# A change to a kernel

A Trainium2 kernel in raw Bass. Each change is traced through the code before it is run; then its result is given, and at the end why.

## The inputs

From the reference program:

~~~python
kernel_name = 'mk_decoder_preln_d2_seqx_r8_11ed19'
~~~

The reference program's inputs, by name, type and shape:

~~~text
x: float32 [8, 256, 128]
ctx_1024: float32 [8, 256, 128]
L0_attn_Wp: float32 [128, 384]
L0_attn_bp: float32 [384]
L0_attn_Wu: float32 [128, 128]
L0_attn_bu: float32 [128]
L0_attn_Wo: float32 [128, 128]
L0_attn_bo: float32 [128]
L0_xattn_igate_kernel: float32 [384, 4]
L0_xattn_igate_bias: float32 [4]
L0_xattn_fgate_kernel: float32 [384, 4]
L0_xattn_fgate_bias: float32 [4]
L0_xattn_rms_scale: float32 [32]
L0_ffn_waff: float32 [8, 128]
L0_ffn_W1: float32 [8, 128, 512]
L0_ffn_b1: float32 [8, 512]
L0_ffn_W2: float32 [8, 512, 128]
L0_ffn_b2: float32 [8, 128]
L0_ffn_affinity_threshold: float32 []
L1_attn_Wg: float32 [128, 128]
L1_attn_bg: float32 [128]
L1_attn_Wv: float32 [128, 128]
L1_attn_bv: float32 [128]
L1_attn_Wd: float32 [128, 128]
L1_attn_bd: float32 [128]
L1_xattn_wq: float32 [128, 128]
L1_xattn_wk: float32 [128, 128]
L1_xattn_wv: float32 [128, 128]
L1_xattn_wo: float32 [128, 128]
L1_ffn_w12: float32 [8, 512, 128]
L1_ffn_w3: float32 [8, 128, 256]
L1_ffn_gate_w: float32 [8, 128]
~~~

## The kernel

This version passes the check below. Parts that the changes do not touch are left out, as marked.

~~~python
from contextlib import ExitStack
import numpy as np
import concourse.bass as bass
from concourse import mybir
F32 = mybir.dt.float32
BF16 = mybir.dt.bfloat16
I32 = mybir.dt.int32
ALU = mybir.AluOpType
ACT = mybir.ActivationFunctionType
AX = mybir.AxisListType
B, S, D = 8, 256, 128
P = 128
T = B * S // P
C = 4
CT = T // C
# ... lines 16 to 37 left out
COLS = {}
C_SLOTS = T + E - 1
C_GROUPS = -(-C_SLOTS // CT)
C_ZERO = C_SLOTS * P
TOP = 2
PARTS = (range(0, T - 2 * CT), range(T - 2 * CT, T - CT), range(T - CT, T))
SLOT_DELAY = 2
F_SLOTS = [TOP * len(part) + E - 1 for part in PARTS]
F_GROUPS = [-(-n // CT) for n in F_SLOTS]
FIRST_SLOT = [sum(F_SLOTS[:p]) for p in range(len(PARTS) + 1)]
FIRST_GROUP = [sum(F_GROUPS[:p]) for p in range(len(PARTS) + 1)]
MAX_SLOTS = max([C_SLOTS] + F_SLOTS)
def _pack_columns():
    at = 0
    for name, width in (("bw", 1), ("bk", 1), ("bu", 1), ("bg", 1), ("bv", 1), ("bd", 1), ("b1", E * FK),
                        ("gq", 8), ("gk", 8), ("gv", 8), ("gbias", 1), ("thr", 1), ("rms", HD), ("bo", D),
                        ("waffT", E), ("gateT", E), ("b2", D), ("prio", E), ("one_row", 1), ("half", 2)):
        COLS[name] = (at, width)
        at += width
    return at
NCOLS = _pack_columns()
CONST = {"ident": (0, P), "neg_ji": (P, P), "neg_ij": (2 * P, P), "before": (3 * P, 2 * S), "after": (3 * P + 2 * S, 2 * S),
         "earlier": (3 * P + 4 * S, P), "tile_sizes": (4 * P + 4 * S, T),
         "slot": (4 * P + 4 * S + T, MAX_SLOTS), "spare": (4 * P + 4 * S + T + MAX_SLOTS, T)}
NCONST = CONST["spare"][0] + T
def build(nc, x, ctx_in, ctxT_in, small_in, const_in, wp_in, wu_in, wo_in, w1_in, w2_in, lw_in, aw_in, sel_in, w12_in, w3_in, out):
    es = ExitStack()
    with es:
        def sb(name, shape, dt=F32):
            return es.enter_context(nc.sbuf_tensor(name, shape, dt))
        def sem(name):
            return es.enter_context(nc.semaphore(name))
        X = sb("X", [P, T, D])
        XN = sb("XN", [P, T, D])
        XNT = [sb(f"XNT{i}", [P, T * P]) for i in range(2)]
        small = sb("small", [P, NCOLS])
        const = sb("const", [P, NCONST])
        ctxT = sb("ctxT", [P, T * P])
        ones = sb("ones", [P, P])
# ... lines 77 to 82 stand in the diff
        lw = sb("lw", [P, 3 * D])
        aw = sb("aw", [P, 2 * QG * OW + 2 * D])
        awq = aw[:, 0:QG * OW].rearrange("p (g m) -> p g m", m=OW)
        awk = aw[:, QG * OW:2 * QG * OW].rearrange("p (g m) -> p g m", m=OW)
        awv = aw[:, 2 * QG * OW:2 * QG * OW + D]
        awo = aw[:, 2 * QG * OW + D:]
        stats = sb("stats", [P, T, 6])
        mv = sb("mv", [P, T, 2])
        vareps = sb("vareps", [P, T])
        rstd = sb("rstd", [P, T])
        neg_mean = sb("neg_mean", [P, T])
        offset = sb("offset", [P, T])
        power = sb("power", [P, 2])
        scan_room = sb("scan_room", [P, 5, 2 * CW])
        gate, tnh, decay, drive, state = (scan_room[:, i, :].rearrange("p (n c) -> p n c", n=2) for i in range(5))
        zpad = sb("zpad", [P, 2, 68 * B])
        gkv = sb("gkv", [P, 8])
        sel_room = sb("sel_room", [P, R * P])
        sel = sel_room[0:3 * R, 0:R * P // 2].bitcast(BF16).rearrange("p (r m) -> p r m", m=P)
        gp = sb("gp", [3 * R, S], BF16)
        g_part = sb("g_part", [R, S], BF16)
        g_i = sb("g_i", [R, S])
        g_f = sb("g_f", [R, S])
        g_n = sb("g_n", [R, S])
        g_l = sb("g_l", [R, S])
        g_e = sb("g_e", [R, S])
        g_cs = sb("g_cs", [R, S])
        g_b = sb("g_b", [R, S])
        g_g = sb("g_g", [R, S])
        g_m = sb("g_m", [R, S])
        bT = sb("bT", [P, 2, 2, R])
        v_room = sb("v_room", [P, 2 * NP * (AD + 1) + OW])
        vaug = v_room[:, 0:T * NH * (HD + 1)].rearrange("p (t h d) -> p t h d", t=T, h=NH)
        score_room = sb("score_room", [P, RING * 3 * CUT])
        cT = score_room[:, 0:2 * NH * CUT].rearrange("p (n c) -> p n c", n=2 * NH)
        hn = sb("hn", [P, 2 * NH])
        hr = sb("hr", [P, 2 * NH])
        hh = sb("hh", [P, 2 * NH, HD])
        hq = sb("hq", [P, 2 * NH, HD])
# ... lines 122 to 207 left out
        psum = es.enter_context(nc.psum_tensor("bank", [P, 8 * 512], F32))
        ps = [psum[:, i * 512:(i + 1) * 512] for i in range(8)]
# ... lines 210 to 255 left out
        a_scan = sem("a_scan")
        a_out = sem("a_out")
        a_add = sem("a_add")
        a_bias = sem("a_bias")
        pool_const = sem("pool_const")
        b_gates = sem("b_gates")
        b_pad = sem("b_pad")
        b_exp = sem("b_exp")
        b_dve = sem("b_dve")
        b_turn = sem("b_turn")
        b_turned = sem("b_turned")
        b_sc = sem("b_sc")
        b_dec = sem("b_dec")
        b_ct = sem("b_ct")
        b_pv = sem("b_pv")
        b_ov = sem("b_ov")
        b_ot = sem("b_ot")
        b_num = sem("b_num")
        c_sq = sem("c_sq")
        c_gb = sem("c_gb")
        c_num = sem("c_num")
        c_wn = sem("c_wn")
        c_wsum = sem("c_wsum")
        c_wsq = sem("c_wsq")
        c_sum = sem("c_sum")
        c_mean = sem("c_mean")
        c_z = sem("c_z")
        c_sig = sem("c_sig")
        c_oh = sem("c_oh")
        c_turn = sem("c_turn")
        c_turned = sem("c_turned")
        c_row = sem("c_row")
        c_cnt = sem("c_cnt")
        c_nd = sem("c_nd")
        c_g0 = sem("c_g0")
        c_g0c = sem("c_g0c")
        c_base = sem("c_base")
        c_badd = sem("c_badd")
        c_zero = sem("c_zero")
        c_totals = sem("c_totals")
# ... lines 296 to 301 stand in the diff
        c_w = sem("c_w")
        c_h = sem("c_h")
        c_act = sem("c_act")
        c_y = sem("c_y")
        c_yc = sem("c_yc")
        slot_stored = [sem(f"slot_stored{g}") for g in range(max([C_GROUPS] + F_GROUPS))]
        token_back = [sem(f"token_back{c}") for c in range(C)]
        c_acc = sem("c_acc")
        d_proj = sem("d_proj")
        d_xn = sem("d_xn")
        d_act = sem("d_act")
        d_scan = sem("d_scan")
        d_turn = sem("d_turn")
        d_add = sem("d_add")
        e_fill = sem("e_fill")
        e_kv = sem("e_kv")
        e_kvc = sem("e_kvc")
        e_kvd = sem("e_kvd")
        e_va = sem("e_va")
        e_kt = sem("e_kt")
        e_ktc = sem("e_ktc")
        e_q = sem("e_q")
        e_qc = sem("e_qc")
        e_turn = sem("e_turn")
        e_turned = sem("e_turned")
        e_i = sem("e_i")
        e_max = sem("e_max")
        e_j = sem("e_j")
        e_p = sem("e_p")
        e_causal = sem("e_causal")
        e_rec = sem("e_rec")
        e_read = sem("e_read")
        e_o = sem("e_o")
        e_od = [sem(f"e_od{i}") for i in range(2)]
        e_ot = [sem(f"e_ot{i}") for i in range(2)]
        e_add = sem("e_add")
        s_w12 = sem("s_w12")
        s_w3 = sem("s_w3")
        f_zero = sem("f_zero")
        f_top = sem("f_top")
# ... lines 342 to 382 left out
        AT_T, AT_J, AT_PV, AT_GROUP = 2, 5, 6, 7
        AT_OUT, AT_Y = 13, 14
        AT_STATS, AT_NORM, AT_XT, AT_GATE = AT_Y + 1, AT_Y + 2, AT_Y + 3, AT_Y + 4
        AT_TOP, AT_PLACE, AT_SEND = AT_Y + 5, AT_Y + 6, AT_Y + 7
# ... lines 387 to 391 left out
        def part_at(step, offset):
            for h, part in enumerate(PARTS):
                if batch_at(step, offset) == part.stop * P // S - 1:
                    return h
            return None
        def slots_at(step, behind=0):
# ... lines 398 to 423 left out
        for step in range(LAST):
            for kind, which in (("t", slot_at(step, AT_T)), ("pv", slot_at(step, AT_PV)), ("group", slot_at(step, AT_GROUP)),
                                ("out", batch_at(step, AT_OUT)), ("y", batch_at(step, AT_Y)), ("norm", chunk_at(step, AT_XT)),
                                ("gate", chunk_at(step, AT_GATE)), ("route", part_at(step, AT_PLACE)), ("slots", turn_at(step))):
                if which is not None:
                    fills.append((kind, which))
        fill_of = {f: n for n, f in enumerate(fills)}
        by_dve = ("t", "group", "y", "gate", "route")
        def fill_bank(f):
            return ps[6 + f % 2]
        def read_count(f):
            mine = fills[f][0] in by_dve
            return sum((kind in by_dve) == mine for kind, _ in fills[:f + 1])
        def wait_read(eng, f):
            eng.wait_ge(e_read if fills[f][0] in by_dve else e_turned, read_count(f))
        block = es.enter_context(nc.Block())
        @block.sync
        def _(sp):
            def load_x(k, tiles):
                sp.dma_start(X[:, tiles, :], x.rearrange("(t p) d -> p t d", p=P)[:, tiles, :]).then_inc(s_x[k], 16)
            load_x(0, slice(0, CT))
            sp.dma_start(const[:, 0:P], const_in[:, 0:P]).then_inc(s_ident, 16)
            sp.dma_start(wp[:], wp_in).then_inc(s_wa, 16)
            sp.dma_start(wu[:], wu_in).then_inc(s_wa, 16)
            load_x(1, slice(CT, T))
            sp.dma_start(wo[:], wo_in).then_inc(s_wa, 16)
            sp.dma_start(const[:, P:], const_in[:, P:]).then_inc(s_const, 16)
            sp.dma_start(ctxT[:], ctxT_in).then_inc(s_ctxT, 16)
            sp.dma_start(aw[:], aw_in).then_inc(s_aw, 16)
            sp.dma_start(sel_room[0:3 * R, 0:R * P // 2], sel_in).then_inc(s_sel, 16)
            for h in range(NH):
                sp.dma_start(vaug[:, :, h, 0:HD],
                             ctx_in.rearrange("(t p) (h d) -> p t h d", p=P, h=NH)[:, :, h, :]).then_inc(s_ctx, 16)
            sp.dma_start(w1, w1_in).then_inc(s_w1, 16)
            sp.dma_start(w2, w2_in).then_inc(s_w2, 16)
            sp.wait_ge(pool_const, 1)
            sp.dma_start(xg_d[0:C_SLOTS * P].rearrange("(t p) d -> p t d", p=P), zero_row.unsqueeze(1).to_broadcast([P, C_SLOTS, P])).then_inc(c_zero, 16)
            sp.dma_start(y_d[C_ZERO:C_ZERO + P], zero_row).then_inc(c_zero, 16)
            for h in range(len(PARTS)):
                sp.dma_start(f_xg_d[h].rearrange("(t p) d -> p t d", p=P), zero_row.unsqueeze(1).to_broadcast([P, F_SLOTS[h], P])).then_inc(f_zero, 16)
            sp.dma_start(lw[:], lw_in).then_inc(s_lw, 16)
            def group_rows(g):
                return g * CT, min((g + 1) * CT, C_SLOTS)
# ... lines 467 to 473 stand in the diff
            sp.wait_ge(e_kvd, 16 * B)
            for b in range(B):
                sp.dma_start(Va[:, b * 2 * NA:(b + 1) * 2 * NA, 0:AD], problems(v_d[b])).then_inc(e_va, 16)
            for g in range(C_GROUPS):
                t0, t1 = group_rows(g)
                sp.wait_ge(c_yc, g + 1)
                sp.dma_start(y_d[t0 * P:t1 * P].rearrange("(t p) d -> p t d", p=P),
                             yg[:, g % C, 0:(t1 - t0) * P].rearrange("p (t d) -> p t d", d=D)).then_inc(slot_stored[g], 16)
            sp.wait_ge(d_add, C)
            sp.dma_start(w12, w12_in).then_inc(s_w12, 16)
            sp.wait_ge(e_kt, 4 * C)
            sp.dma_start(w3, w3_in).then_inc(s_w3, 16)
            def load_slots(h):
                sp.wait_ge(f_sent[h], 16 * TOP * len(PARTS[h]))
                if h == 0:
                    sp.wait_ge(e_j, SETS // 2 + 1)
                else:
                    sp.wait_ge(e_j, SETS)
                    sp.wait_ge(e_turn, fill_of["slots", (h - 1, F_GROUPS[h - 1] - 1)] + 1)
                for g in range(F_GROUPS[h]):
                    t0, t1 = group_tiles(h, g)
                    sp.dma_start(slot_rows_of(h, g), f_xg_d[h][t0 * P:t1 * P].rearrange("(t p) d -> p t d", p=P)).then_inc(slot_load[g], 16)
            for b in range(B):
                if b == B - 1:
                    load_slots(0)
                sp.wait_ge(e_o, NA // OG * (b + 1))
                sp.dma_start(problems(o_d[2 * b:2 * b + 2]), Os[:, b % 2]).then_inc(e_od[b % 2], 16)
                sp.wait_ge(e_od[b % 2], 16 * (b // 2 + 1))
                if b >= 2:
                    sp.wait_ge(e_turn, fill_of["out", b - 2] + 1)
                sp.dma_start(Otm[:, b % 2], o_d[2 * b:2 * b + 2].rearrange("i p d -> p i d")).then_inc(e_ot[b % 2], 16)
            for n in range(FIRST_GROUP[-1]):
                if n + 2 in FIRST_GROUP[1:-1]:
                    load_slots(FIRST_GROUP.index(n + 2))
                h, g = part_and_group(n)
                t0, t1 = group_tiles(h, g)
                sp.wait_ge(f_yc, n + 1)
                sp.dma_start(f_y_d[h][t0 * P:t1 * P].rearrange("(t p) d -> p t d", p=P),
                             f_yg[:, n % 4, 0:(t1 - t0) * P].rearrange("p (t d) -> p t d", d=D)).then_inc(slot_stored[g], 16)
            rows = out.rearrange("(t p) d -> p t d", p=P)
            for c in range(C):
                sp.wait_ge(f_acc, c + 1)
                sp.dma_start(rows[:, c * CT:(c + 1) * CT, :], X[:, c * CT:(c + 1) * CT, :]).then_inc(s_out, 16)
            sp.wait_ge(s_out, 16 * C)
        @block.gpsimd
        def _(pool):
            pool.memset(ones[:], 1.0)
            pool.memset(power[:, 0:1], -0.5)
            pool.memset(power[:, 1:2], 0.5).then_inc(pool_seq, 1)
            pool.memset(zpad[:], 0.0)
# ... lines 524 to 529 stand in the diff
            def rstd_of(c):
                ln_count[0] += 1
                pool.wait_ge(var_ready, ln_count[0])
                t0, t1 = c * CT, (c + 1) * CT
                pool.tensor_tensor(rstd[:, t0:t1], vareps[:, t0:t1], power[:, 0:1].to_broadcast([P, CT]), ALU.pow).then_inc(rstd_ready, 1)
            pool.wait_ge(pool_seq, 1)
            pool.wait_ge(s_small, 16)
            pow_count = [0]
            def scale_and_offset(c):
                ln_count[0] += 1
                pow_count[0] += 1
                pool.wait_ge(var_ready, ln_count[0])
                t0, t1 = c * CT, (c + 1) * CT
                pool.tensor_tensor(rstd[:, t0:t1], vareps[:, t0:t1], power[:, 0:1].to_broadcast([P, CT]), ALU.pow).then_inc(a_pow, 1)
                pool.wait_ge(a_pow, pow_count[0])
                pool.tensor_tensor(offset[:, t0:t1], neg_mean[:, t0:t1], rstd[:, t0:t1], ALU.mult).then_inc(rstd_ready, 1)
            for c in range(C):
                scale_and_offset(c)
            for c in range(C):
                pool.wait_ge(xn_ready, c + 1)
                if c < 2:
                    pool.wait_ge(s_x[c], 16)
                ch = X[:, c * CT:(c + 1) * CT, :]
                pool.tensor_tensor(ch, ch, col("bo").unsqueeze(1).to_broadcast([P, CT, D]), ALU.add).then_inc(a_bias, 1)
            pool.tensor_tensor(gkv[:], col("gk"), col("gv"), ALU.add).then_inc(pool_seq, 1)
            pool.wait_ge(pool_seq, 2)
            for n, g in enumerate((col("gq"), gkv[:])):
                z = zpad[:, n, :].rearrange("p (b s) -> p b s", s=68)
                for k in range(2):
                    last = pool.tensor_copy(z[:, :, 32 * k:32 * k + 4],
                                            g[:, 4 * k:4 * k + 4].unsqueeze(1).to_broadcast([P, B, 4]))
            last.then_inc(b_pad, 1)
            for c in range(C):
                scale_and_offset(c)
            pool.wait_ge(c_wsum, 1)
            pool.tensor_tensor(wn[:], wsum[:], power[:, 1:2].to_broadcast([P, E]), ALU.pow)
            for b in range(B):
                if chunk_behind(b + 1) is not None:
                    rstd_of(chunk_behind(b + 1))
                pool.wait_ge(pow_asked, b + 1)
                pool.tensor_tensor(hv[:], hv2[:], power[:, 0:1].to_broadcast([P, 2 * NH]), ALU.pow).then_inc(pow_done, 1)
            for c in range(EARLY, C):
                rstd_of(c)
            pool.wait_ge(c_sq, T)
            pool.tensor_tensor(xnm[:], xsq[:], power[:, 1:2].to_broadcast([P, T]), ALU.pow).then_inc(pow_done, 1)
            pool.wait_ge(c_zero, 32)
# ... lines 576 to 582 stand in the diff
                pool.wait_ge(slot_stored[g], 16)
            def fetch_tokens(c, which):
                for t in which:
                    t += c * CT
                    pool.indirect_dma_start(out=XN[:, t, :], out_offset=None, in_=y_d,
                                            in_offset=bass.IndirectOffsetOnAxis(ap=from_row[:, t:t + 1], axis=0)).then_inc(token_back[c], 16)
            fetch_tokens(0, range(CT))
            for c in range(C):
                if c + 1 < C:
                    fetch_tokens(c + 1, range(CT - 1))
                if c < 2:
                    rstd_of(c)
                else:
                    scale_and_offset(c)
                if c + 1 < C:
                    fetch_tokens(c + 1, range(CT - 1, CT))
            for c in range(C):
                rstd_of(c)
            for step in range(LAST):
                v = set_at(step, AT_J)
                if v is not None:
                    pool.wait_ge(e_p, v + 1)
                    for n in problems_of(v):
                        cells = pT[:, v % RING, n % 3, :].rearrange("p (a c) -> p a c", c=P)[:, 0::2, :]
                        last = pool.affine_select(cells, cells, [[0, 2], [1, P]], ALU.is_ge, 0.0, base=0, channel_multiplier=-1)
                    last.then_inc(e_causal, 1)
                c = chunk_at(step, AT_STATS)
                if c is not None:
                    rstd_of(c)
                for i in range(T):
                    h = part_at(step, AT_SEND + i)
                    if h is not None and i < len(PARTS[h]):
                        if i == 0:
                            pool.wait_ge(f_zero, 16 * len(PARTS))
                            pool.wait_ge(f_sorted, h + 1)
                        t = PARTS[h].start + i
                        for j in range(TOP):
                            pool.indirect_dma_start(out=f_xg_d[h], out_offset=bass.IndirectOffsetOnAxis(ap=f_rows[:, j, t:t + 1], axis=0),
                                                    in_=XN[:, t, :], in_offset=None).then_inc(f_sent[h], 16)
            for h, part in enumerate(PARTS):
                for g in range(F_GROUPS[h]):
                    pool.wait_ge(slot_stored[g], 16 * loads_of(h, g))
                for t in part:
                    for j in range(TOP):
                        pool.indirect_dma_start(out=f_back_rows[:, j, t, :], out_offset=None, in_=f_y_d[h],
                                                in_offset=bass.IndirectOffsetOnAxis(ap=f_rows[:, j, t:t + 1], axis=0)).then_inc(token_back[t // CT], 16)
        @block.scalar
        def _(act):
# ... lines 631 to 639 left out
            def apply_norm(c):
                ln_applied[0] += 1
                act.wait_ge(rstd_ready, ln_applied[0])
                for t in range(c * CT, (c + 1) * CT):
                    last = act.activation(XN[:, t, :], X[:, t, :], ACT.Identity, bias=offset[:, t:t + 1], scale=rstd[:, t:t + 1])
# ... lines 645 to 707 left out
            def next_layer(c):
                cp(c)
                for t in range(c * CT, (c + 1) * CT):
                    act.activation(sqj[:], XN[:, t, :], ACT.Square, accum_out=xsq[:, t:t + 1]).then_inc(c_sq, 1)
# ... lines 712 to 755 left out
            def spread(bank, c, q):
                return (bank[:].rearrange("p (g m t) -> p m t g", g=4, t=NA),
                        slice(BC * NA // OG * c, BC * NA // OG * (c + 1)), slice(4 * q, 4 * q + 4))
            def copy_keys(k):
                c, q = divmod(k, 4)
                act.wait_ge(e_kt, k + 1)
                src, _, parts = spread(ps[6 + k % 2], c, q)
# ... lines 763 to 767 left out
            def d_apply(c):
                act.wait_ge(rstd_ready, D_AT[3, c] + 1)
                act.wait_ge(c_acc, c + 1)
                for t in range(c * CT, (c + 1) * CT):
                    last = act.activation(XN[:, t, :], X[:, t, :], ACT.Identity, bias=offset[:, t:t + 1], scale=rstd[:, t:t + 1])
# ... lines 773 to 800 left out
            for step in range(LAST):
                v = set_at(step, AT_J)
# ... lines 803 to 809 left out
                if m is not None:
# ... lines 811 to 814 left out
                    act.activation(OV[:, m % 2, :], fill_bank(f)[:, 0:S], ACT.Copy).then_inc(e_turned, 1)
                b = batch_at(step, AT_OUT)
                if b is not None:
# ... lines 818 to 821 left out
                    act.activation(OT[:, b % 2, :], fill_bank(f)[:, 0:2 * P], ACT.Copy).then_inc(e_turned, 1)
                c = chunk_at(step, AT_XT)
                if c is not None:
                    f = fill_of["norm", c]
                    act.wait_ge(e_turn, f + 1)
                    act.activation(XNT[0][:, c * CW:(c + 1) * CW], fill_bank(f)[:], ACT.Copy).then_inc(e_turned, 1)
                turn = turn_at(step)
                if turn is not None:
                    f = fill_of["slots", turn]
                    n = FIRST_GROUP[turn[0]] + turn[1]
                    t0, t1 = group_tiles(*turn)
                    w = (t1 - t0) * P
                    act.wait_ge(e_turn, f + 1)
                    if n == 0:
                        act.wait_ge(e_j, SETS)
                    if n >= 2:
                        h, g = part_and_group(n - 2)
                        act.wait_ge(f_h, FIRST_SLOT[h] + group_tiles(h, g)[1])
                    act.activation(f_xgT[:, n % 2, 0:w], fill_bank(f)[:, 0:w], ACT.Copy).then_inc(e_turned, 1)
                h = part_at(step, AT_TOP)
                if h is not None:
                    part = slice(PARTS[h].start, PARTS[h].stop)
                    act.wait_ge(f_d, h + 1)
                    act.activation(f_e[:, part], f_z[:, part], ACT.Exp).then_inc(f_ex, 1)
                slot = slots_at(step)
                if slot is not None:
                    n = FIRST_SLOT[slot[0]] + slot[1]
                    act.wait_ge(f_h, n + 1)
                    if n >= 2:
                        act.wait_ge(f_mul, n - 1)
                    act.activation(f_hS[:, n % 2, 0:GH, :], ps[n % 2][:, 0:GH * P].rearrange("p (k c) -> p k c", k=GH),
                                   ACT.Silu).then_inc(f_silu, 1)
        @block.tensor
        def _(pe):
            ln_count = [0]
            def turn_xn(c):
                n = ln_count[0]
                pe.wait_ge(xn_ready, n + 1)
                if n >= 2:
                    pe.wait_ge(xnt_ready, n - 1)
                for i in range(CT):
                    last = pe.transpose(ps[n % 2][:, i * P:(i + 1) * P], XN[:, c * CT + i, :], ident)
# ... lines 864 to 869 stand in the diff
                if n >= 1:
                    pe.wait_ge(xnt_ready, n)
                for i in range(CT):
                    last = pe.transpose(A_TURN[:, i * P:(i + 1) * P], XN[:, c * CT + i, :], ident)
                last.then_inc(xnt_turned, 1)
            def a_project(c, k):
                if k == 0:
                    pe.wait_ge(xnt_ready, c + 1)
                if c == 0 and k == 0:
                    pe.wait_ge(s_wa, 48)
                if c >= 2:
                    if k < 2:
                        pe.wait_ge(a_gate, 2 * (c - 2) + k + 1)
                    else:
                        pe.wait_ge(a_drive, c - 1)
                w = wp[:, k * D:(k + 1) * D] if k < 2 else wu[:]
                pe.matmul(ps[A_BANK[c % 2][k]][:], w, XNT[0][:, c * CW:(c + 1) * CW], start=True, stop=True).then_inc(a_proj, 1)
            def a_output(c):
                pe.wait_ge(a_scan, c + 1)
                if c >= 1:
                    pe.wait_ge(a_add, c)
                for i in range(CT):
                    last = pe.matmul(A_OUT[:, i * P:(i + 1) * P], state[:, c % 2, i * P:(i + 1) * P], wo[:], start=True, stop=True)
                last.then_inc(a_out, 1)
            def ctx_gates(c):
                if c == 0:
                    pe.wait_ge(b_pad, 1)
                    pe.wait_ge(s_ctxT, 16)
                    pe.wait_ge(a_gate, 2 * C - 3)
                for b in range(BC * c, BC * (c + 1)):
                    pe.matmul(ps[G_BANK][0:2 * R, 0:S], zpad[:, 1, b * 64:b * 64 + 64], ctxT[:, b * S:(b + 1) * S], start=(b == 0), stop=False)
            def x_gates(c):
                pe.wait_ge(xnt_ready, C + c + 1)
                for b in range(BC * c, BC * (c + 1)):
                    last = pe.matmul(ps[G_BANK][0:2 * R, 0:S], zpad[:, 0, b * 64:b * 64 + 64], XNT[1][:, b * S:(b + 1) * S],
                                     start=False, stop=(b == B - 1))
                last.then_inc(b_gates, 1)
            def keys_values(b):
                if b == 0:
# ... lines 909 to 957 left out
            def b_scores(r):
# ... lines 959 to 972 left out
                pe.matmul(dk[:, 0:P], ident_b[:], neg_ji_b[:], start=False, stop=True)
                pe.matmul(dk[:, S:CUT], sel[:, r, :], gp[:, P:S], start=True, stop=False)
                pe.matmul(dk[:, S:CUT], ident_b[:], neg_ji_b[:], start=False, stop=True)
# ... lines 976 to 1027 left out
            for c in range(C):
                if c >= 2:
                    pe.wait_ge(c_turned, c - 1)
                for src, bank in ((aff, 2 + 2 * (c % 2)), (oh, 3 + 2 * (c % 2))):
                    for i in range(CT):
                        last = pe.transpose(ps[bank][0:E, i * P:(i + 1) * P], src[:, c * CT + i, :], ident)
# ... lines 1034 to 1047 left out
                    pe.wait_ge(c_turned, C + c - 1)
                for i in range(CT):
                    last = pe.transpose(ps[2 + c % 2][0:E, i * P:(i + 1) * P], ndisp[:, c * CT + i, :], ident)
                last.then_inc(c_turn, 1)
            pe.wait_ge(c_g0c, 1)
            for c in range(C):
                pe.wait_ge(c_turned, C + c + 1)
                if c >= 2:
                    pe.wait_ge(c_badd, c - 1)
                for i in range(CT):
                    o = ps[6 + c % 2][:, i * P:(i + 1) * P]
                    t = c * CT + i
                    pe.matmul(o, ndT[:, t * P:(t + 1) * P], G0[:], start=True, stop=False)
                    last = pe.matmul(o, ones[0:E, :], col("b2")[0:E, :], start=False, stop=True)
                last.then_inc(c_base, 1)
            def c_turn_group(g):
                pe.wait_ge(slot_load[g], 16)
                if g >= 2:
                    pe.wait_ge(c_xtc, g - 1)
                for t in range(g * CT, min((g + 1) * CT, C_SLOTS)):
                    last = pe.transpose(ps[g % 2][:, (t % CT) * P:(t % CT + 1) * P], xg[:, t, :], ident)
                last.then_inc(c_xt, 1)
            def c_hidden(n):
                pe.wait_ge(c_xtc, n // CT + 1)
                pe.wait_ge(c_w, n + 1)
                if n >= 2:
                    pe.wait_ge(c_act, n - 1)
                for k in range(FK):
                    last = pe.matmul(ps[2 + n % 2][:, k * P:(k + 1) * P], w1_now[:, n % 2, k * P:(k + 1) * P],
                                     xgT[:, (n // CT) % C, (n % CT) * P:(n % CT + 1) * P], start=True, stop=True)
                last.then_inc(c_h, 1)
            def c_down(n):
                g, i = divmod(n, CT)
                e = pe.value_load(expert_of[0:1, n:n + 1], min_val=0, max_val=E - 1)
                pe.wait_ge(c_act, n + 1)
                if i == 0 and g >= 2:
                    pe.wait_ge(c_yc, g - 1)
                for k in range(FK):
                    last = pe.matmul(ps[6 + g % 2][:, i * P:(i + 1) * P], hS[:, n % 2, k, :], w2[:, bass.ds(e, 1), k, :],
                                     start=(k == 0), stop=(k == FK - 1))
# ... lines 1088 to 1093 stand in the diff
                    c_hidden(n)
                    if n % CT == 0 and n // CT + 1 < C_GROUPS:
                        c_turn_group(n // CT + 1)
                if n >= 1:
                    c_down(n - 1)
            def d_turn_norm(layer, c):
                if layer == 4:
                    pe.wait_ge(d_act, 3 * C - 1)
                    pe.wait_ge(xn_ready, 3 * C + 2 + c + 1)
                elif c < 2:
                    pe.wait_ge(xn_ready, 3 * C + c + 1)
                else:
                    pe.wait_ge(d_xn, c - 1)
                if c >= 1:
                    pe.wait_ge(xnt_ready, D_AT[layer, c])
                for i in range(CT):
                    last = pe.transpose(ps[(layer - 3) * 3][:, i * P:(i + 1) * P], XN[:, c * CT + i, :], ident)
                last.then_inc(xnt_turned, 1)
            def d_project(c, k):
                if k == 0:
                    pe.wait_ge(xnt_ready, D_AT[3, c] + 1)
                if c >= 1:
                    pe.wait_ge(d_act, 3 * (c - 1) + k + 1)
                pe.matmul(ps[2 + k][:], lw[:, k * D:(k + 1) * D], XNT[1][:, c * CW:(c + 1) * CW], start=True, stop=True).then_inc(d_proj, 1)
            def d_output(c):
                pe.wait_ge(d_scan, c + 1)
                if c >= 2:
                    pe.wait_ge(d_add, c - 1)
                for i in range(CT):
                    last = pe.transpose(D_OUT[c % 2][:, i * P:(i + 1) * P], drive[:, c % 2, i * P:(i + 1) * P], ident)
                last.then_inc(d_turn, 1)
            def by_head(w, moving, c, q, bank):
                tokens = moving[:, c * CW:(c + 1) * CW].rearrange("p (m j t) -> p j m t", j=OG, t=NA)
                for g in range(4 * q, 4 * q + 4):
                    for j in range(OG):
                        last = pe.matmul(bank[OW * j:OW * (j + 1), (g - 4 * q) * P:(g - 4 * q + 1) * P], w[:, g, :], tokens[:, j], start=True, stop=True)
                return last
            pe.wait_ge(c_yc, C_GROUPS)
            def keys(k):
                c, q = divmod(k, 4)
# ... lines 1134 to 1147 left out
            def mask(bank):
                cells = bank[:].rearrange("p (a b c) -> p a b c", a=2, b=2)[:, :, 0, :]
                pe.matmul(cells, ident_b[:], neg_ij_b[:].unsqueeze(1).to_broadcast([P, 2, P]), start=True, stop=False, skip_group_check=True)
# ... lines 1151 to 1185 left out
                    first_pass(c - 1)
            pe.wait_ge(e_qc, 4 * C)
            pe.wait_ge(e_va, 16 * B)
            pe.wait_ge(e_fill, 1)
            def next_fill(kind, which):
                f = fill_of[kind, which]
                if f >= 2:
                    wait_read(pe, f - 2)
                return f
            for step in range(LAST):
                u, v = set_at(step, 0), set_at(step, AT_J)
                m = slot_at(step, AT_T)
                if m is not None:
                    f = next_fill("t", m)
                    pe.wait_ge(e_max, last_set(m) + 1)
                    at = m % RING * P
                    pe.transpose(fill_bank(f)[:, 0:P], first_max_of[:, at:at + P], ident).then_inc(e_turn, 1)
                if v is not None:
                    if v >= 1:
                        pe.wait_ge(e_p, v)
                    wait_read(pe, fill_of["t", problems_of(v)[-1] // OG])
                    for n in problems_of(v):
                        m, rows, q = place_of(n)
                        pe.matmul(ps[3 + n % 3][:, 0:S], KT[rows, m, 0:P], QM[rows, m % AHEAD, :], start=True, stop=True)
                    for n in problems_of(v):
                        m, rows, q = place_of(n)
                        last = pe.matmul(ps[3 + n % 3][:, S:CUT], KT[rows, m, P:S], QM[rows, m % AHEAD, P:S], start=True, stop=True)
                    last.then_inc(e_j, 1)
                m = slot_at(step, AT_PV)
                if m is not None:
                    f = next_fill("pv", m)
                    pe.wait_ge(e_causal, last_set(m) + 1)
                    for i in range(2):
                        for j in range(OG):
                            n = m * OG + j
                            o = fill_bank(f)[OW * j:OW * (j + 1), i * P:S]
                            w = v_room[:, (2 * n + i) * (AD + 1):(2 * n + i) * (AD + 1) + OW]
                            last = pe.matmul(o, w, pT[:, n // 3 % RING, n % 3, i * S:CUT if i else S], start=(i == 0), stop=(i == 1))
                    last.then_inc(e_turn, 1)
# ... lines 1225 to 1230 stand in the diff
                    last.then_inc(e_turn, 1)
                b = batch_at(step, AT_OUT)
                if b is not None:
                    f = next_fill("out", b)
                    pe.wait_ge(e_ot[b % 2], 16 * (b // 2 + 1))
                    for i in range(2):
                        last = pe.transpose(fill_bank(f)[:, i * P:(i + 1) * P], Otm[:, b % 2, i, :], ident)
                    last.then_inc(e_turn, 1)
                b = batch_at(step, AT_Y)
                if b is not None:
                    f = next_fill("y", b)
                    wait_read(pe, fill_of["out", b])
                    for i in range(2):
                        last = pe.matmul(fill_bank(f)[:, i * P:(i + 1) * P], OT[:, b % 2, i * P:(i + 1) * P], awo, start=True, stop=True)
                    last.then_inc(e_turn, 1)
                c = chunk_at(step, AT_XT)
                if c is not None:
                    f = next_fill("norm", c)
                    pe.wait_ge(xn_ready, 4 * C + 2 + c + 1)
                    for i in range(CT):
                        last = pe.transpose(fill_bank(f)[:, i * P:(i + 1) * P], XN[:, c * CT + i, :], ident)
                    last.then_inc(e_turn, 1)
                c = chunk_at(step, AT_GATE)
                if c is not None:
                    f = next_fill("gate", c)
                    wait_read(pe, fill_of["norm", c])
                    for i in range(CT):
                        t = c * CT + i
                        last = pe.matmul(fill_bank(f)[:, i * E:(i + 1) * E], XNT[0][:, t * P:(t + 1) * P], col("gateT"), start=True, stop=True)
                    last.then_inc(e_turn, 1)
                h = part_at(step, AT_PLACE)
                if h is not None:
                    f = next_fill("route", h)
                    pe.wait_ge(f_top, h + 1)
                    width = len(PARTS[h]) * E
                    sent = disp[:, PARTS[h].start:PARTS[h].stop, :].rearrange("p t e -> p (t e)")
                    pe.matmul(fill_bank(f)[:, 0:width], cst("earlier"), sent, start=True, stop=True)
                    pe.matmul(fill_bank(f)[:, width:2 * width], ones[:], sent, start=True, stop=True).then_inc(e_turn, 1)
                turn = turn_at(step)
                if turn is not None:
                    f = next_fill("slots", turn)
                    h, g = turn
                    pe.wait_ge(slot_load[g], 16 * loads_of(h, g))
                    rows = slot_rows_of(h, g)
                    t0, t1 = group_tiles(h, g)
                    for i in range(t1 - t0):
# ... lines 1277 to 1282 stand in the diff
                    h, m = slot
                    n = FIRST_SLOT[h] + m
                    wait_read(pe, fill_of["slots", (h, m // CT)])
                    pe.wait_ge(f_w, n + 1)
                    if n == 0:
                        pe.wait_ge(e_max, SETS)
                    if n >= 2:
                        pe.wait_ge(f_mul, n - 1)
                    turned = f_xgT[:, (FIRST_GROUP[h] + m // CT) % 2, (m % CT) * P:(m % CT + 1) * P]
                    for k in range(2 * GH):
                        last = pe.matmul(ps[n % 2][:, k * P:(k + 1) * P], w12_now[:, n % 2, k * P:(k + 1) * P], turned, start=True, stop=True)
                    last.then_inc(f_h, 1)
                slot = slots_at(step, 1)
                if slot is not None:
                    h, m = slot
                    n = FIRST_SLOT[h] + m
                    group = FIRST_GROUP[h] + m // CT
                    e = pe.value_load(f_expert_of[0:1, n:n + 1], min_val=0, max_val=E - 1)
                    pe.wait_ge(f_mul, n + 1)
                    if n == 0:
                        pe.wait_ge(s_w3, 16)
                        pe.wait_ge(e_p, SETS)
                    if m % CT == 0 and group >= 2:
                        pe.wait_ge(f_yc, group - 1)
                    for k in range(GH):
                        last = pe.matmul(ps[3 + group % 2][:, (m % CT) * P:(m % CT + 1) * P], f_hS[:, n % 2, GH + k, :], w3[:, bass.ds(e, 1), k, :],
                                         start=(k == 0), stop=(k == GH - 1))
                    last.then_inc(f_y, 1)
        @block.vector
        def _(dve):
            chain = [0]
            ln_count = [0]
            def link(ins):
                chain[0] += 1
                ins.then_inc(dve_seq, 1)
                dve.wait_ge(dve_seq, chain[0])
            def tile_stats(t0, t1):
                for t in range(t0, t1):
                    last = dve.bn_stats(stats[:, t, :], X[:, t, :])
                link(last)
# ... lines 1323 to 1328 left out
            def tile_apply(c, i):
# ... lines 1330 to 1333 left out
                last = dve.tensor_scalar(XN[:, t, :], X[:, t, :], mv[:, t, 0:1], rstd[:, t:t + 1], ALU.subtract, ALU.mult)
# ... lines 1335 to 1397 left out
            dve.tensor_copy(ident_b[:], ident)
# ... lines 1399 to 1528 left out
                dve.scalar_tensor_tensor(out=cj[:, 0, lo], in0=row[:, lo], scalar=own, in1=cst("before")[:, m:m + S][:, lo],
                                         op0=ALU.is_ge, op1=ALU.mult, accum_out=cnt[:, 0, t:t + 1])
                dve.scalar_tensor_tensor(out=cj[:, 1, hi], in0=row[:, hi], scalar=own, in1=cst("after")[:, m:m + S][:, hi],
                                         op0=ALU.is_gt, op1=ALU.mult, accum_out=cnt[:, 1, t:t + 1]).then_inc(c_cnt, 1)
# ... lines 1533 to 1576 left out
            def c_residual(c):
# ... lines 1578 to 1581 left out
                dve.tensor_tensor(ch, XN[:, c * CT:(c + 1) * CT, :], ch, ALU.add).then_inc(c_acc, 1)
# ... lines 1583 to 1636 left out
            def route(h):
# ... lines 1638 to 1641 left out
                place, last = slot_places(len(PARTS[h]), fill_bank(f)[:, 0:width], fill_bank(f)[:, width:2 * width])
# ... lines 1643 to 1671 left out
            for step in range(LAST):
# ... lines 1673 to 1681 left out
                if m is not None:
# ... lines 1683 to 1686 left out
                    for i in range(2):
                        half = slice(i * P, (i + 1) * P)
                        last = dve.scalar_tensor_tensor(out=QM[:, m % AHEAD, half], in0=fill_bank(f)[:, 0:P], scalar=col("half")[:, i:i + 1],
# ... lines 1690 to 1694 left out
                if g is not None:
# ... lines 1696 to 1700 left out
                    o = fill_bank(f)[:, 0:2 * P].rearrange("p (i a d) -> p i a d", i=2, d=OW)
# ... lines 1702 to 1708 left out
                if b is not None:
# ... lines 1710 to 1712 left out
                    dve.tensor_tensor(xx, fill_bank(f)[:, 0:2 * P].rearrange("p (t d) -> p t d", d=D), xx, ALU.add).then_inc(e_read, 1)
# ... lines 1714 to 1722 left out
                if c is not None:
                    f = fill_of["gate", c]
                    dve.wait_ge(e_turn, f + 1)
                    dve.tensor_copy(aff[:, c * CT:(c + 1) * CT], fill_bank(f)[:, 0:CT * E].rearrange("p (t e) -> p t e", e=E)).then_inc(e_read, 1)
                h = part_at(step, AT_TOP)
# ... lines 1728 to 1730 left out
                h = part_at(step, AT_PLACE)
# ... lines 1732 to 1778 left out
        before = (s[None, :] < (h * P + i)[:, None]).astype(np.float32)
# ... lines 1780 to 1846 left out
~~~

## The check

Each version is built for the chip and then run in the instruction-level simulator with its race detector on. The run must end, and the outputs must be finite and agree with the reference within bounds. A version can fail by a data race, a semaphore race, a deadlock, NaN or inf, wrong values, a read of memory that it has not written, or a refusal by the build. The simulator fills memory that was never written with NaN and refuses most reads of bytes that still belong to an earlier tile. The race detector takes semaphore waits and drains, with what follows from them, as order. Queue order serves between TensorE's matmuls and transposes, except in the row-tile case below; on another engine it does not order a compute instruction's write after an earlier compute instruction's read, whatever the distance. It also counts as data races, when nothing orders them, two engines on one PSUM bank and 32-partition quadrant, reads included; two matmuls from different row tiles of one tiling mode into one bank and quadrant; and two Pool instructions in which different Q7 cores both read or both write the same 16 partitions, the cores being counted from each operand's start partition. A wait on an engine's compute instruction covers its earlier compute instructions. Most reads of SBUF or PSUM bytes last written under another tensor's name are refused, padding included.

## Change 1, to the kernel above

~~~diff
--- before.py
+++ after.py
@@ -77,6 +77,7 @@
         ident_b = sb("ident_b", [P, P], BF16)
         neg_ji_b = sb("neg_ji_b", [P, P], BF16)
         neg_ij_b = sb("neg_ij_b", [P, P], BF16)
+        warm = sb("warm", [P, 512], BF16)
         wp = sb("wp", [P, 3 * D])
         wu = sb("wu", [P, D])
         wo = sb("wo", [P, D])
@@ -296,6 +297,7 @@
         c_rows = sem("c_rows")
         c_expert = sem("c_expert")
         c_sent = sem("c_sent")
+        c_last_sent = sem("c_last_sent")
         slot_load = [sem(f"slot_load{g}") for g in range(max([C_GROUPS] + F_GROUPS))]
         c_xt = sem("c_xt")
         c_xtc = sem("c_xtc")
@@ -467,7 +469,8 @@
             for b in range(B):
                 sp.wait_ge(e_kvc, b + 1)
                 sp.dma_start(v_d[b].rearrange("i p d -> p i d"), v_tm[:, b]).then_inc(e_kvd, 16)
-            sp.wait_ge(c_sent, 16 * T)
+            sp.wait_ge(c_sent, 16 * (T - 2))
+            sp.wait_ge(c_last_sent, 16 * 2)
             for g in range(C_GROUPS):
                 t0, t1 = group_rows(g)
                 sp.dma_start(xg[:, t0:t1, :], xg_d[t0 * P:t1 * P].rearrange("(t p) d -> p t d", p=P)).then_inc(slot_load[g], 16)
@@ -524,6 +527,7 @@
             pool.memset(gz[:], 0.0)
             pool.memset(zero_row, 0.0)
             pool.memset(first_max_of[:], 0.0)
+            pool.memset(warm[:], 1.0)
             pool.memset(v_room[:, T * NH * (HD + 1):T * NH * (HD + 1) + HW], 0.0)
             pool.memset(vaug[:, :, :, HD:HD + 1], 1.0).then_inc(pool_const, 1)
             ln_count = [0]
@@ -576,7 +580,7 @@
             pool.wait_ge(c_rows, 1)
             for t in range(T):
                 pool.indirect_dma_start(out=xg_d, out_offset=bass.IndirectOffsetOnAxis(ap=to_row[:, t:t + 1], axis=0),
-                                        in_=XN[:, t, :], in_offset=None).then_inc(c_sent, 16)
+                                        in_=XN[:, t, :], in_offset=None).then_inc(c_sent if t < T - 2 else c_last_sent, 16)
             pool.memset(v_room[:, 2 * NP * (AD + 1):], 0.0)
             pool.memset(Va[:, :, AD:AD + 1], 1.0).then_inc(e_fill, 1)
             for g in range(C_GROUPS):
@@ -864,6 +868,9 @@
                 last.then_inc(xnt_turned, 1)
                 ln_count[0] += 1
             pe.wait_ge(s_ident, 16)
+            def keep_busy(bank, n, columns=512):
+                for _ in range(n):
+                    pe.matmul(bank[:, 0:columns], ident_b[:], warm[:, 0:columns], start=True, stop=True)
             def turn_front(layer, c):
                 n = layer * C + c
                 pe.wait_ge(xn_ready, n + 1)
@@ -1088,6 +1095,8 @@
                 last.then_inc(c_y, 1)
             pe.wait_ge(c_badd, C)
             pe.wait_ge(c_expert, 1)
+            pe.wait_ge(c_sent, 16 * (T - 2))
+            keep_busy(ps[4], 16)
             c_turn_group(0)
             for n in range(C_SLOTS + 1):
                 if n < C_SLOTS:
@@ -1225,6 +1234,8 @@
                 m = slot_at(step, AT_GROUP)
                 if m is not None:
                     f = next_fill("group", m)
+                    if part_at(step, AT_PLACE) == 0:
+                        keep_busy(fill_bank(f), 8)
                     wait_read(pe, fill_of["pv", m])
                     for i in range(2):
                         last = pe.transpose(fill_bank(f)[:, i * P:(i + 1) * P], OV[:, m % 2, i * P:(i + 1) * P], ident)
@@ -1277,6 +1288,8 @@
                         last = pe.transpose(fill_bank(f)[:, i * P:(i + 1) * P], rows[:, i, :], ident)
                     last.then_inc(e_turn, 1)
                 if u is not None and u >= 2:
+                    if u < AT_J:
+                        keep_busy(ps[3], 7)
                     first_pass(u)
                 slot = slots_at(step)
                 if slot is not None:
~~~

### Trace

**Step 1. Hunks in order.**
1. A new SBUF tensor `warm`, [128, 512] BF16, which is 1024 bytes per partition.
2. A new semaphore `c_last_sent`.
3. The sync queue's single wait `c_sent >= 16*T` becomes `c_sent >= 16*(T-2)` plus `c_last_sent >= 32`.
4. A Pool `memset(warm[:], 1.0)` ahead of the `pool_const` increment.
5. The scatter loop increments `c_sent` for t = 0..13 and `c_last_sent` for t = 14, 15.
6. A helper `keep_busy`: n matmuls of `ident_b` by `warm` into a bank, `start=True, stop=True`.
7. Before `c_turn_group(0)`, PE waits `c_sent >= 16*(T-2)` and runs 16 matmuls into `ps[4]`.
8. In the "group" fill, 8 matmuls into `fill_bank(f)` when `part_at(step, AT_PLACE) == 0`.
9. Before `first_pass(u)`, for 2 <= u < AT_J, 7 matmuls into `ps[3]`.

**Step 2. Semaphore counts.** T = 8*256/128 = 16. Fourteen scatters put 14*16 = 224 on `c_sent`, and two put 32 on `c_last_sent`. Both thresholds are final totals.

Could the PE wait be met by a mixture of increments? That would happen if all 16 scatters shared one semaphore: the Trainium skill's DMA engine page says in-flight DMAs sharing a semaphore can fill each other's count. Here 224 is reached only when all fourteen have fully landed, so the split closes the question.

The sync queue still covers all sixteen before reading `xg_d`, since it waits on both totals. No other printed line waits on `c_sent`; the omitted ranges cannot be inspected for one.

**Step 3. Can the new PE wait deadlock?** Pool issues the scatters after `c_zero` 32 and `c_rows` 1. PE already had to pass `slot_load[0] >= 16` in `c_turn_group(0)`, directly after the new lines. The sync queue issues that load only after every scatter. The new wait is therefore implied by one PE made already, with no PE instruction between them except the new matmuls, which wait for nothing.

**Step 4. Who writes `warm` and `ident_b` before PE reads them?** `warm` is written in full, 512 columns on 128 partitions, by the Pool memset. `ctx_gates(0)` has `pe.wait_ge(b_pad, 1)`. `b_pad` comes from a Pool compute instruction later than the memset, and a wait on an engine's compute instruction covers its earlier compute instructions. The first `keep_busy` call stands far after that.

`ident_b` is written by `dve.tensor_copy(ident_b[:], ident)` and is already read by PE in `b_scores`. The DVE wait for that read is in omitted lines. Nothing printed writes `warm` again, and it aliases no room. The memset's Pool neighbours all start at partition 0 of other tensors, so each core keeps its own partitions.

**Step 5. Operand legality.** Stationary [128, 128] BF16, moving [128, 512] BF16, and output 512 fp32 = 2048 bytes, exactly one bank. K and M are both 128. All groups open and close in one instruction, so no accumulation stays open.

**Step 6. `ps[4]` in the routing phase.** Earlier writers include the transposes of `aff` for odd c (bank 2 + 2*1 = 4). For c = 3 the reader counts in the first C increments of `c_turned`. The base loop's last trip waits `c_turned >= C + 3 + 1 = 8`, so that read is finished.

Could DVE still be reading a row or totals bank? `c_expert >= 1` and the scatters behind `c_rows` place PE after routing is finished, and `c_badd >= C` closes banks 6 and 7.

Next users: `c_turn_group` uses banks 0/1, `c_hidden` 2/3, `c_down` 6/7. The next printed PE user of bank 4 is `d_project` with k = 2, later on PE's own queue and with `start=True`. Its reader waits on `d_proj`, which follows the dummy matmuls. The Trainium skill's tensor engine page says matmuls start and end in program order.

**Step 7. The "group" fill.** `next_fill("group", m)` runs first, waiting for the read of f-2, the previous holder of the same bank 6 + f%2. The dummy matmuls come after it.

Can they hit the "pv" result, whose wait comes later? If pv's index is f-1 it lies in the other bank; if it is f-2 or older, its read is already covered. The later wait guards `OV` in SBUF, which the dummies do not touch.

The transposes then overwrite columns 0:256, and DVE reads only `[:, 0:2 * P]` after `e_turn` f+1. Columns 256:512 hold finite leftovers no reader of that fill takes. When `part_at` gives None, the comparison is false.

**Step 8. `ps[3]` in the attention loop.** u = `set_at(step, 0)` gives calls at u = 2, 3, 4: 21 matmuls. The second pass, which uses `ps[3 + n % 3]`, starts at set offset AT_J = 5, so no exponent read of bank 3 is live yet.

Earlier users: `d_project` k = 1, and `d_turn_norm(4, c)` with (4-3)*3 = bank 3. The latter's copy feeds XNT, which the query matmuls read; PE waits `e_qc >= 4 * C` before the loop, and that rests on those queries. Query banks, wherever they lie, are covered by the same wait.

Does `first_pass` itself use bank 3? Its body is omitted. The reuse waits point to banks 0 to 2: `f_h` takes banks 0/1 after `e_max >= SETS`, while `f_y` takes banks 3/4 after `e_p >= SETS`.

**Step 9. Mixed row sizes in bank 3.** The step-4 dummies use 128 rows; the step-5 second pass uses `KT[rows, ...]`, apparently row tiles. No PE wait is certain to cover the last seven dummies. The rule names different row tiles of one tiling mode, and a full-array matmul belongs to another mode. The skill's tensor engine page states that matmuls complete in order, so the later `start=True` write lands last. This is the access least covered by a semaphore.

**Step 10. Space.** `warm` costs 1 KiB and one semaphore is added. Neither total can be formed from the printed lines.

**Step 11. Forecast.** No fault is found. The riskiest new access is the `ps[3]` write in front of `first_pass`: `pe.wait_ge(e_qc, 4 * C)` closes its earlier readers and AT_J = 5 keeps it ahead of later ones. What remains is unseen lines, mainly the body of `first_pass` and the space total. The version is expected to pass.

Verdict before the run: it passes the check (chance of passing: 86 in 100).

### Result

The version passed the check. It also gave the right result on a Trainium2 chip.

## Why change 1 passed

A near version failed with a semaphore race:

~~~text
SemaphoreRace: PE (I-2652) waits for semaphore $172 c_sent >= 224, which can be met by Pool (I-314) (incremented it to 16), Pool (I-317) (incremented it to 32), Pool (I-320) (incremented it to 48), Pool (I-323) (incremented it to 64), Pool (I-326) (incremented it to 80), Pool (I-329) (incremented it to 96), Pool (I-332) (incremented it to 112), Pool (I-335) (incremented it to 128), Pool (I-338) (incremented it to 144), Pool (I-341) (incremented it to 160), Pool (I-344) (incremented it to 176), Pool (I-347) (incremented it to 192), Pool (I-350) (incremented it to 208), Pool (I-353) (incremented it to 224) and also by Pool (I-320) (incremented it to 48), Pool (I-323) (incremented it to 64), Po [cut]
~~~

From that version to this one:

~~~diff
--- before.py
+++ after.py
@@ -298,4 +298,5 @@
         c_expert = sem("c_expert")
         c_sent = sem("c_sent")
+        c_last_sent = sem("c_last_sent")
         slot_load = [sem(f"slot_load{g}") for g in range(max([C_GROUPS] + F_GROUPS))]
         c_xt = sem("c_xt")
@@ -469,5 +470,6 @@
                 sp.wait_ge(e_kvc, b + 1)
                 sp.dma_start(v_d[b].rearrange("i p d -> p i d"), v_tm[:, b]).then_inc(e_kvd, 16)
-            sp.wait_ge(c_sent, 16 * T)
+            sp.wait_ge(c_sent, 16 * (T - 2))
+            sp.wait_ge(c_last_sent, 16 * 2)
             for g in range(C_GROUPS):
                 t0, t1 = group_rows(g)
@@ -579,5 +581,5 @@
             for t in range(T):
                 pool.indirect_dma_start(out=xg_d, out_offset=bass.IndirectOffsetOnAxis(ap=to_row[:, t:t + 1], axis=0),
-                                        in_=XN[:, t, :], in_offset=None).then_inc(c_sent, 16)
+                                        in_=XN[:, t, :], in_offset=None).then_inc(c_sent if t < T - 2 else c_last_sent, 16)
             pool.memset(v_room[:, 2 * NP * (AD + 1):], 0.0)
             pool.memset(Va[:, :, AD:AD + 1], 1.0).then_inc(e_fill, 1)
@@ -1094,5 +1096,5 @@
             pe.wait_ge(c_badd, C)
             pe.wait_ge(c_expert, 1)
-            pe.wait_ge(c_sent, 16 * (T - CT // 2))
+            pe.wait_ge(c_sent, 16 * (T - 2))
             keep_busy(ps[4], 16)
             c_turn_group(0)
~~~

The place most easily broken is the new PE wait `pe.wait_ge(c_sent, 16 * (T - 2))`, which asks for fourteen of the sixteen scatters while all sixteen may be in flight. The scatter line keeps it right: `.then_inc(c_sent if t < T - 2 else c_last_sent, 16)`. Only fourteen DMAs then increment `c_sent`, so 14 * 16 = 224 is its final total and just one set of increments can reach it.

In the near version all sixteen went to `c_sent`, with a total of 256. Its PE wait had the same value: `16 * (T - CT // 2)` with CT = 4 is 224. The message lists I-314 to I-353, the first fourteen, and then a second set beginning at I-320, which leaves out I-314 and I-317. A threshold below the total could therefore be met by different increments. The rule comes from the message; the Trainium skill's DMA page agrees that DMAs in flight on one semaphore fill each other's counts.

In the original kernel the only printed wait, `sp.wait_ge(c_sent, 16 * T)`, asked for the full total. The split keeps that coverage, because the sync queue now waits for both totals before it loads from `xg_d`. The early PE wait only starts dummy matmuls; `c_turn_group(0)` still waits on `slot_load[0]`.

The trace in hindsight. The forecast was right. Step 2 decided it: it recounted 224 and 32 as final totals and named the mixture that a shared semaphore would allow, which is what the near version's message reports. Step 8 rested on the left-out body of `first_pass` and on the left-out `set_at`. Step 9 took `KT[rows, ...]` for row tiles and placed the full-array matmul in another mode by inference. Step 10 could form no total. The result settles the space doubt for the build and shows that the checker found no fault in the bank 3 writes; the chip run gave the right result as well.

To carry over. When a new wait asks for only some of a set of DMAs in flight, check that its threshold is the full total of its semaphore, or that each increment it does not count is ordered after the wait or after the increments it counts; if another DMA increments it with neither order, the wait can be met by the wrong ones. When increments are split over two semaphores, check that every older wait for the whole set now waits for both.
